# A change to a kernel

A Trainium2 kernel in raw Bass. Each change is traced through the code before it is run; then its result is given, and at the end why.

## The inputs

From the reference program:

~~~python
kernel_name = 'mk_seq_preln_d1_jaxref_r8_267e6a'
~~~

The reference program's inputs, by name, type and shape:

~~~text
L0_attn_x: float32 [32, 256, 128]
L0_attn_Wz: float32 [128, 128]
L0_attn_bz: float32 [128]
L0_attn_Wh: float32 [128, 128]
L0_attn_bh: float32 [128]
L0_ffn_ln_g: float32 [128]
L0_ffn_ln_b: float32 [128]
L0_ffn_abel_w: float32 [128, 128]
L0_ffn_abel_b: float32 [128]
L0_ffn_gate_w_moe: float32 [128, 8]
L0_ffn_gate_b_moe: float32 [8]
L0_ffn_w1: float32 [8, 128, 512]
L0_ffn_b1: float32 [8, 512]
L0_ffn_w2: float32 [8, 512, 128]
L0_ffn_b2: float32 [8, 128]
L0_ffn_gens: float32 [3, 128, 128]
L0_ffn_mix_w: float32 [256, 1]
L0_ffn_mix_b: float32 [1]
~~~

## The kernel

This version passes the check below. Parts that the changes do not touch are left out, as marked.

~~~python
from contextlib import ExitStack
import concourse.bass as bass
from concourse import mybir
F32 = mybir.dt.float32
F16 = mybir.dt.float16
BF16 = mybir.dt.bfloat16
I32 = mybir.dt.int32
U32 = mybir.dt.uint32
ALU = mybir.AluOpType
ACT = mybir.ActivationFunctionType
AX = mybir.AxisListType
P = 128
EPS = 1e-5
A_GUARD = 1e-8
WSCALE = 256.0
MAGIC = float(0x5F3759DF)
def gru_moe_block(nc, x, wz, bz, wh, bh, ln_g, ln_b, abel_w, abel_b, gate_w, gate_b,
                  w1, b1, w2, b2, gens, mix_w, mix_b, out):
    B, T, D = x.shape
    E, _, DF = w1.shape
    NROT = gens.shape[0]
    assert D == P and T % P == 0 and DF % P == 0
    TOK = B * T
    NT = TOK // P
    CT = 4
    NCH = NT // CT
    CW = CT * P
    BPC = CW // T
    FB = DF // P
    NP = E * (E - 1) // 2
    HT = 2
    TS = HT * P
    REGION = TOK + TS
    SPARE = NP * REGION
    NS = TOK // TS + NP - 1
    ROW = P + 5
    W_LO, W_HI, SCALE_R, MEAN_R, TOKEN = P, P + 1, P + 2, P + 3, P + 4
    NX = 4
    RB = 4
    NG = -(-NS // RB)
    XT = NT // NX
    SQUARINGS = NCH - 2 * RB
    assert NS + RB <= P and TOK % TS == 0 and NCH % RB == 0
# ... lines 44 to 47 left out
    slots = nc.dram_tensor("slots", [SPARE + TS, ROW], F32).ap()
    ctx = ExitStack()
    with ctx:
        def sb(name, shape, dt=F32):
            return ctx.enter_context(nc.sbuf_tensor(name, shape, dt))
        def sem(name):
            return ctx.enter_context(nc.semaphore(name))
        bank = [ctx.enter_context(nc.psum_tensor(f"bank{i}", [P, 512], F32)) for i in range(8)]
        ident = sb("ident", [P, P])
        ident2 = sb("ident2", [P, P])
        tri = sb("tri", [P, P], BF16)
        ones_b = sb("ones_b", [P, P], BF16)
        ones_f = sb("ones_f", [1, P])
        ones_h = sb("ones_h", [2, P], F16)
        pair_no = sb("pair_no", [P, NP])
        pad_base = sb("pad_base", [P, NP])
        lo_tab = sb("lo_tab", [P, NP])
        hi_tab = sb("hi_tab", [P, NP])
# ... lines 66 to 68 left out
        zero_row = sb("zero_row", [P, HT, ROW])
# ... lines 70 to 75 left out
        beta_c = sb("beta_c", [P, 2])
        aw_n = sb("aw_n", [P, P])
        ab_r = sb("ab_r", [1, P])
# ... lines 79 to 81 left out
        b1_n = sb("b1_n", [E * FB, P])
        w2_n = sb("w2_n", [P, E * FB, P])
        b2_n = sb("b2_n", [E, P])
        mix_r = sb("mix_r", [1, 2 * P + 1])
# ... lines 86 to 93 left out
        ab_hl = sb("ab_hl", [2, P], F16)
        ab_s = sb("ab_s", [2, P])
        ab_h = sb("ab_h", [2, P], F16)
        ab_l = sb("ab_l", [2, P])
        w1_hi = sb("w1_hi", [P, E, DF], F16)
        w1_lo = sb("w1_lo", [P, E, DF], F16)
        b1_t = sb("b1_t", [P, E * FB])
        b1_s = sb("b1_s", [P, E * FB])
        w2_hi = sb("w2_hi", [P, E * FB, P], F16)
        w2_lo = sb("w2_lo", [P, E * FB, P], F16)
        b2_t = sb("b2_t", [P, E, 2])
        b2_s = sb("b2_s", [2, E * P])
        b2_h = sb("b2_h", [2, E * P], F16)
        b2_l = sb("b2_l", [2, E * P])
        b2_hl = sb("b2_hl", [2, E * P], F16)
        mix_b_all = sb("mix_b_all", [P, 2 * P + 1])
        mixb_h = sb("mixb_h", [P, 1])
# ... lines 111 to 117 left out
        rot = sb("rot", [P, P])
# ... lines 119 to 134 left out
        h_row = sb("h_row", [P, CW])
        x1 = sb("x1", [P, CT, P])
        rows = [sb(f"rows{i}", [P, CT, ROW]) for i in range(RB)]
        y2_t = sb("y2_t", [P, CW])
# ... lines 139 to 146 left out
        gaps = sb("gaps", [P, CT])
        th = sb("th", [P, CT])
        pr1 = sb("pr1", [P, CT])
        pair = sb("pair", [P, CT])
        hot = sb("hot", [P, CT, NP], BF16)
        hsum = sb("hsum", [P, NP])
        carry = sb("carry", [P, NP], BF16)
        rsel = sb("rsel", [P, CT, NP])
        rank = sb("rank", [P, CT])
        pos = [sb(f"pos{i}", [P, CT], I32) for i in range(RB)]
        pad_at = sb("pad_at", [1, NP], I32)
        cnt_i = sb("cnt_i", [P, 2, NP], I32)
        pl = sb("pl", [P, 6, NP])
        pc = sb("pc", [P, 8])
        plan_f = sb("plan_f", [P, 3])
# ... lines 162 to 164 left out
        x_hi = [sb(f"x_hi{i}", [P, TS], F16) for i in range(2)]
        x_lo = [sb(f"x_lo{i}", [P, TS], F16) for i in range(2)]
        h_hi = [[sb(f"h_hi{k}{i}", [P, FB, TS], F16) for i in range(2)] for k in range(2)]
        h_lo = [[sb(f"h_lo{k}{i}", [P, FB, TS], F16) for i in range(2)] for k in range(2)]
# ... lines 169 to 178 left out
        h_f = [in_x(FB * HT).rearrange("p (f s) d -> p f (s d)", f=FB) for k in range(2)]
# ... lines 180 to 184 left out
        w2_t = [in_x(FB) for i in range(2)]
        w2_f = [in_x(FB) for i in range(2)]
# ... lines 187 to 190 left out
        w2_in = sem("w2_in")
# ... lines 192 to 200 left out
        f_copied = sem("f_copied")
        rot_psum = sem("rot_psum")
        rot_ready = sem("rot_ready")
        w1_s_done = sem("w1_s_done")
        w1_hi_done = sem("w1_hi_done")
        w1_ready = sem("w1_ready")
        w2t_psum = sem("w2t_psum")
        w2t_copied = sem("w2t_copied")
        w2r_psum = sem("w2r_psum")
        w2r_copied = sem("w2r_copied")
# ... lines 211 to 217 stand in the diff
        xn_ready = sem("xn_ready")
        xt_psum = sem("xt_psum")
        xt_ready = sem("xt_ready")
        u_psum = sem("u_psum")
        v_psum = sem("v_psum")
        tneg_ready = sem("tneg_ready")
        hcand_ready = sem("hcand_ready")
# ... lines 225 to 227 left out
        h_psum = sem("h_psum")
        h_copied = sem("h_copied")
        x1_ready = sem("x1_ready")
# ... lines 231 to 234 left out
        y2t_psum = sem("y2t_psum")
        y2t_ready = sem("y2t_ready")
        lg_psum = sem("lg_psum")
# ... lines 238 to 240 left out
        gap_ready = sem("gap_ready")
        th_ready = sem("th_ready")
        hot_ready = sem("hot_ready")
        carry_ready = sem("carry_ready")
        rank_psum = sem("rank_psum")
        rank_done = sem("rank_done")
        rank_sum = sem("rank_sum")
# ... lines 248 to 254 stand in the diff
        plan_psum = sem("plan_psum")
        plan_ready = sem("plan_ready")
        row_in = [sem(f"row_in{i}") for i in range(RB)]
        x_psum = sem("x_psum")
        xhi_ready = sem("xhi_ready")
        xlo_ready = sem("xlo_ready")
        up_psum = [sem(f"up_psum{k}") for k in range(2)]
# ... lines 262 to 279 left out
        def after(eng, s, n):
            if not isinstance(n, int) or n > 0:
                eng.wait_ge(s, n)
        def wait_apart(eng, *waits):
            waits = [(s, n if isinstance(n, int) else eng.to_reg(n)) for s, n in waits]
            eng.wait_ge(consts, CONSTS)
            for s, n in waits:
                after(eng, s, n)
# ... lines 288 to 296 left out
        def load_experts(eng, table, group):
            table.clear()
            _, v = nc.values_load_multi_w_load_instructions(
                plan_e[:, bass.ds(group, 1), :].rearrange("p a n -> p (a n)"), engines=[eng], min_val=0, max_val=E - 1,
# ... lines 301 to 303 left out
        def known(j, n):
            return j if isinstance(j, int) else None
# ... lines 306 to 329 left out
        BIAS = 9
        NEWTON1 = NEWTON + 2
        ROUTE = 11
        CONSTS = 19 + 2 * NP
# ... lines 334 to 336 left out
        PLAN = 15
        @block.sync
        def _(sp):
            for dst, src in ((wz_n[:], wz), (wh_n[:], wh), (bz_c[:], bz.rearrange("(p a) -> p a", a=1)),
                             (bh_c[:], bh.rearrange("(p a) -> p a", a=1))):
                sp.dma_start(dst, src).then_inc(attn_in, 16)
            sp.dma_start(a_1.rearrange("p (g d) -> p g d", g=NROT), gens.rearrange("g p d -> p g d")).then_inc(gens_in, 16)
            def load_x(c):
                sp.dma_start(x_all[:, c * XT:(c + 1) * XT, :], x_tiles[:, c * XT:(c + 1) * XT, :]).then_inc(x_in[c], 16)
            load_x(0)
            for dst, src in (
                (g_c[:], ln_g.rearrange("(p a) -> p a", a=1)),
                (beta_c[:, 0:1], ln_b.rearrange("(p a) -> p a", a=1)),
                (beta_c[:, 1:2], ln_b.rearrange("(p a) -> p a", a=1)),
                (aw_n[:], abel_w), (ab_r[:], abel_b.rearrange("(a n) -> a n", a=1)),
                (gw_n[:], gate_w), (gb_r[:], gate_b.rearrange("(a n) -> a n", a=1)),
                (b1_n[:], b1.rearrange("e (f p) -> (e f) p", p=P)), (b2_n[:], b2),
                (mix_r[:, 0:2 * P], mix_w.rearrange("n a -> a n")),
                (mix_r[:, 2 * P:2 * P + 1], mix_b.rearrange("(a n) -> a n", a=1)),
            ):
                sp.dma_start(dst, src).then_inc(small_in, 16)
            for c in range(1, NX):
                load_x(c)
            sp.dma_start(w1_n[:], w1.rearrange("e d f -> d e f")).then_inc(w1_in, 16)
            sp.dma_start(w2_n[:].rearrange("p (e f) d -> p e f d", e=E),
                         w2.rearrange("e (f p) d -> p e f d", p=P)).then_inc(w2_in, 16)
            sp.wait_ge(consts, CONSTS)
            sp.dma_start(slots[SPARE:SPARE + TS, :].rearrange("(s p) r -> p s r", p=P), zero_row[:]).then_inc(spare_in, 16)
            sp.wait_ge(spare_in, 16)
            sp.wait_ge(pads_ready, 1)
# ... lines 367 to 384 stand in the diff
            n = [0]
            def done(ins):
                n[0] += 1
                ins.then_inc(consts, 1)
            done(pool.memset(ident[:], 0.0))
            done(pool.memset(ident2[:], 0.0))
            done(pool.memset(tri[:], 1.0))
            done(pool.memset(ones_b[:], 1.0))
            done(pool.memset(ones_f[:], 1.0))
            done(pool.memset(ones_h[:], 1.0))
            done(pool.memset(row_sel[:], 0.0))
            done(pool.memset(zero_row[:], 0.0))
            done(pool.memset(pl[:, 5, :], 1.0))
            done(pool.memset(carry[:], 0.0))
            pool.wait_ge(consts, n[0])
            done(pool.memset(zero_row[:, :, TOKEN:TOKEN + 1], float(TOK)))
            done(pool.affine_select(out=ident[:], in_=ident[:], compare_op=ALU.not_equal, fill=1.0,
# ... lines 402 to 409 left out
            done(pool.iota(pair_no[:], pattern=[[1, NP]], base=0, channel_multiplier=0, **exact))
            done(pool.iota(pad_base[:], pattern=[[REGION, NP]], base=0, channel_multiplier=0, **exact))
# ... lines 412 to 417 left out
            def step(i, half, par, quarter, slot):
                ii = known(i, 0)
                if ii is None or ii < NCH:
                    pool.wait_ge(h_copied, i + 1)
                    after(pool, y2_ready, i)
                    pool.tensor_tensor(x1[:].rearrange("p t d -> p (t d)"), h_row[:],
                                       x_all[:, bass.ds(i * CT, CT), :].rearrange("p t d -> p (t d)"),
                                       ALU.add).then_inc(x1_ready, 1)
                if ii is None:
                    pool.wait_ge(w1_hi_done, i - RB + 1)
                    ex = bass.ds(i - RB, 1)
                    pool.tensor_tensor(w1_lo[:, ex, :].rearrange("p a n -> p (a n)"), w1_s[par],
                                       w1_hi[:, ex, :].rearrange("p a n -> p (a n)"), ALU.subtract).then_inc(w1_ready, 1)
                if ii is None or ii >= 2:
                    wait_apart(pool, (pos_ready, i - 1))
                    s = (slot - 2) % RB
                    for t in range(CT):
                        pool.indirect_dma_start(
                            out=slots, out_offset=bass.IndirectOffsetOnAxis(ap=pos[s][:, t:t + 1], axis=0),
                            in_=rows[s][:, t, :], in_offset=None).then_inc(scattered[s], 16)
            walk(pool, step, NCH, RB)
            def tile(j, half, par, quarter, slot):
                jj = known(j, 0)
                if jj is None or jj >= 2:
                    after(pool, stored[par], 16 * HT * (half - 1))
# ... lines 443 to 448 left out
                    for h in range(HT):
                        pool.indirect_dma_start(
                            out=out_rows, out_offset=bass.IndirectOffsetOnAxis(ap=tok_i[par][:, h:h + 1], axis=0),
                            in_=fin[par][:, h, :], in_offset=None, bounds_check=TOK - 1, oob_is_err=False,
                        ).then_inc(stored[par], 16)
                if jj is None or 1 <= jj <= NS:
                    pool.wait_ge(dot_ready, j)
                    after(pool, part_done, j - 1)
                    pool.tensor_tensor(diff, cat[1 - par][:, :, P:2 * P], cat[1 - par][:, :, 0:P],
                                       ALU.subtract).then_inc(diff_ready, 1)
            walk(pool, tile, NS, RB)
            for k, s in enumerate(stored):
                pool.wait_ge(s, 16 * HT * ((NS + 1 - k) // 2))
        @block.scalar
        def _(act):
# ... lines 464 to 470 left out
            done(act.mul(nbz[:], bz_c[:], -0.5))
            act.wait_ge(prep_pe, 1)
            done(act.copy(wzh_t[:].rearrange("p a b -> p (a b)"), bank[0][:, 0:2 * P]))
            act.wait_ge(prep_pe, 2)
            done(act.copy(a_1t, bank[1][:, 0:RG]))
            act.wait_ge(prep_pe, 3)
            done(act.copy(a_2, bank[1][:, 0:RG]))
            done(act.copy(a_2t, bank[2][:, 0:RG]))
            act.wait_ge(prep_pe, 4)
            done(act.copy(a_3, bank[3][:, 0:RG]))
            done(act.mul(a_4t, bank[4][:, 0:RG], 1.0 / 24.0))
            def normalize(i, par):
                after(act, xt_psum, i - 1)
                for t in range(CT):
                    c = i * CT + t
# ... lines 486 to 495 stand in the diff
                act.wait_ge(v_psum, i + 1)
# ... lines 497 to 504 stand in the diff
            done(act.copy(gb_all[:], bank[7][:, 0:E]))
            assert n[0] == ACT_PREP
            act.wait_ge(prep_pe, PE_PREP)
            act.copy(emt[0][:], bank[7][:, 0:RG]).then_inc(sq_copied, 1)
# ... lines 509 to 515 stand in the diff
                    normalize(i + 2, par)
# ... lines 517 to 522 stand in the diff
                    act.copy(emt[1 - par][:], bank[7][:, 0:RG]).then_inc(sq_copied, 1)
                    ex = bass.ds(i - RB, 1)
                    act.wait_ge(x1_ready, i)
                    act.activation(w1_s[par], w1_n[:, ex, :].rearrange("p a n -> p (a n)"), ACT.Identity,
                                   scale=g256[:, 0:1]).then_inc(w1_s_done, 1)
                    act.wait_ge(w1_s_done, i - RB + 1)
# ... lines 529 to 565 stand in the diff
                    if e >= 1:
                        act.wait_ge(w2r_psum, e)
                    act.copy(w2_t[(e + 1) % 2].rearrange("p f d -> p (f d)"), bank[(3, 0)[(e + 1) % 2]][:])\
                       .then_inc(w2t_copied, 1)
                act.wait_ge(w2r_psum, e + 1)
# ... lines 571 to 577 stand in the diff
                jj = known(j, 0)
                if slot == 0 and (jj is None or jj < NS):
                    load_experts(mybir.EngineType.Activation, experts, quarter)
                def up(k):
                    e = experts[slot][k]
                    after(act, hlo_ready[k], j)
                    for f in range(FB):
                        if f % 2 == 0:
                            act.wait_ge(up_psum[k], 2 * j + f // 2 + 1)
                        ins = act.activation(h_f[k][:, f, :], bank[1 + 2 * k + f // 2][:, f % 2 * TS:(f % 2 + 1) * TS],
                                             ACT.Gelu, bias=b1_s[:, bass.ds(e * FB + f, 1)], scale=1.0 / WSCALE)
                        if f % 2:
                            ins.then_inc(h_ready[k], 1)
                if jj == 0:
                    act.wait_ge(x_psum, 1)
                    act.copy(x_hi[0][:], bank[0][:, 0:TS]).then_inc(xhi_ready, 1)
                if jj is None or jj < NS:
                    up(0)
                if jj is None or jj >= 2:
                    act.wait_ge(dot_ready, j - 1)
                    act.activation(tg[:], dot[par][:], ACT.Tanh, bias=mixb_h[:], scale=0.5).then_inc(tg_ready, 1)
                if jj is None or jj < NS - 1:
                    act.wait_ge(x_psum, j + 2)
                    after(act, up_psum[1], 2 * j)
                    act.copy(x_hi[1 - par][:], bank[0][:, 0:TS]).then_inc(xhi_ready, 1)
                if jj is None or jj < NS:
                    up(1)
                    act.wait_ge(abel_psum, j + 1)
                    after(act, part_done, j - 1)
                    act.activation(cat[par][:, :, 0:P], bank[7][:, 0:TS].rearrange("p (s d) -> p s d", s=HT), ACT.Gelu,
                                   scale=1.0 / WSCALE).then_inc(abel_ready, 1)
                    act.wait_ge(h_ready[1], 2 * (j + 1))
                    after(act, down_psum[1], j - 1)
                    act.copy(h_hi[1][par][:], h_f[1]).then_inc(hhi_done[1], 1)
                    after(act, fin_ready, j - 1)
# ... lines 613 to 617 left out
            walk(act, tile, NS, RB)
        @block.tensor
        def _(pe):
# ... lines 621 to 624 left out
            def mm(o, lhs, rhs, start=True, stop=True):
                return pe.matmul(o, lhs, rhs, start=start, stop=stop)
            def g(t, k):
                return t[:, k * P:(k + 1) * P]
            pe.wait_ge(consts, CONSTS)
            pe.wait_ge(attn_in, 64)
            pe.transpose(bank[0][:, 0:P], wz_n[:], ident[:])
            done(pe.transpose(bank[0][:, P:2 * P], wh_n[:], ident[:]))
            pe.wait_ge(prep_dve, 1)
            for k in range(NROT):
                ins = pe.transpose(g(bank[1], k), g(a_1, k), ident[:])
            done(ins)
            pe.wait_ge(prep_act, 4)
            for k in range(NROT):
                mm(g(bank[1], k), g(a_1t, k), g(a_1, k))
                ins = mm(g(bank[2], k), g(a_1, k), g(a_1t, k))
            done(ins)
            pe.wait_ge(prep_act, 6)
            for k in range(NROT):
# ... lines 644 to 661 stand in the diff
                mm(g(bank[5], k), g(a_4t, k), g(q_s, k), stop=False)
                ins = mm(g(bank[5], k), ident[:], g(p_s, k), start=False)
            done(ins)
            pe.wait_ge(small_in, 16 * 11)
            pe.wait_ge(prep_dve, 8)
            mm(bank[7][:, 0:E], beta_all[:], gw_n[:], stop=False)
            done(mm(bank[7][:, 0:E], ones_f[:], gb_r[:], start=False))
            pe.wait_ge(sq_copied, 1)
            pe.wait_ge(prep_act, ACT_PREP)
            for k in range(NROT):
# ... lines 672 to 677 stand in the diff
                    mm(g(bank[5], k), g(et, k), g(e, k), stop=False)
                    mm(g(bank[5], k), ident2[:], g(e, k), start=False)
                    mm(g(bank[7], k), g(e, k), g(et, k), stop=False)
                    ins = mm(g(bank[7], k), ident2[:], g(et, k), start=False)
                ins.then_inc(sq_psum, 1)
            def first_two():
                e, et = em[SQUARINGS % 2], emt[SQUARINGS % 2]
                mm(g(bank[5], 0), g(et, 0), g(e, 1), stop=False)
                mm(g(bank[5], 0), ident[:], g(e, 0), start=False, stop=False)
                mm(g(bank[5], 0), ident[:], g(e, 1), start=False)
                mm(g(bank[5], 1), g(e, 1), g(et, 0), stop=False)
                mm(g(bank[5], 1), ident[:], g(et, 0), start=False, stop=False)
                mm(g(bank[5], 1), ident[:], g(et, 1), start=False).then_inc(f_psum, 1)
            def rotation():
                e = em[SQUARINGS % 2]
                mm(g(bank[5], 2), f_s[:, 1, :], g(e, 2), stop=False)
                mm(g(bank[5], 2), ident[:], f_s[:, 0, :], start=False, stop=False)
                mm(g(bank[5], 2), ident[:], g(e, 2), start=False, stop=False)
                mm(g(bank[5], 2), ident[:], ident[:], start=False).then_inc(rot_psum, 1)
            def step(i, half, par, quarter, slot):
                ii = known(i, 0)
                a = ii is None or ii < NCH
# ... lines 700 to 714 stand in the diff
                if ii is not None and NCH - RB <= ii < NCH:
                    pe.wait_ge(w1_in, 16)
                    k = ii - (NCH - RB)
                    for ex in range(k * E // RB, (k + 1) * E // RB):
                        for f in range(FB):
                            ins = mm(bank[7][:, 128 + ex * FB + f:129 + ex * FB + f], w1_n[:, ex, f * P:(f + 1) * P],
# ... lines 721 to 726 stand in the diff
                    after(pe, rank_done, i - 2)
                    r = bank[6][:, P:P + CT * NP]
                    mm(r, tri[:], hot[:].rearrange("p t n -> p (t n)"), stop=False)
                    r3 = r.rearrange("p (t n) -> p t n", t=CT)
                    for t in range(CT - 1):
                        mm(r3[:, t + 1:CT, :], ones_b[:],
                           hot[:, t:t + 1, :].broadcast_to([P, CT - 1 - t, NP]), start=False, stop=False)
                    mm(r3, ones_b[:], carry[:].rearrange("p (a n) -> p a n", a=1).broadcast_to([P, CT, NP]),
                       start=False).then_inc(rank_psum, 1)
                if b:
                    pe.wait_ge(y2_ready, i)
                    after(pe, y2t_ready, i - 1)
                    for t in range(CT):
                        ins = pe.transpose(g(bank[4], t), rows[(slot - 1) % RB][:, t, 0:P], ident[:])
                    ins.then_inc(y2t_psum, 1)
                if a:
                    pe.wait_ge(scan_done, i + 1)
                    after(pe, h_copied, i)
# ... lines 745 to 750 stand in the diff
                    after(pe, rank_done, i - 1)
                    for t in range(CT):
                        ins = mm(bank[6][:, t * E:(t + 1) * E], g(y2_t, t), gw[:])
                    ins.then_inc(lg_psum, 1)
# ... lines 755 to 779 stand in the diff
                    pe.wait_ge(bias_copied, 1)
                if ex >= 2:
                    pe.wait_ge(w2r_copied, ex - 1)
                for f in range(FB):
                    ins = mm(g(bank[(4, 1)[ex % 2]], f), w2_t[ex % 2][:, f, :], rot[:])
# ... lines 785 to 794 stand in the diff
                if slot == 0:
                    load_experts(mybir.EngineType.PE, experts, quarter)
                def turn(j, slot, n):
                    pe.wait_ge(row_in[slot], 16 * n)
                    after(pe, xlo_ready, j)
                    for h in range(HT):
                        ins = pe.transpose(bank[0][:, h * P:(h + 1) * P], srow[slot][:, h, 0:P], ident[:])
                    ins.then_inc(x_psum, 1)
                def up(k):
                    e = experts[slot][k]
                    pe.wait_ge(xlo_ready, j + 1)
                    for f in range(FB):
                        if f % 2 == 0:
                            after(pe, h_ready[k], 2 * j - 1 + f // 2)
                        o = bank[1 + 2 * k + f // 2][:, f % 2 * TS:(f % 2 + 1) * TS]
                        hi = w1_hi[:, bass.ds(e, 1), f * P:(f + 1) * P].rearrange("p a n -> p (a n)")
                        lo = w1_lo[:, bass.ds(e, 1), f * P:(f + 1) * P].rearrange("p a n -> p (a n)")
# ... lines 812 to 816 left out
                def down(k):
                    e = experts[slot - 1][k]
                    pe.wait_ge(hlo_ready[k], j)
                    after(pe, ylo_done if k == 0 else nonabel_ready, j - 1)
                    for f in range(FB):
                        at = bass.ds(e * FB + f, 1)
                        hi, lo = (w[:, at, :].rearrange("p a n -> p (a n)") for w in (w2_hi, w2_lo))
# ... lines 824 to 828 left out
                    for h in range(HT):
                        ins = mm(g(bank[5 + k], h), ones_h[:], b2_hl[:, bass.ds(e * P, P)], start=False, stop=(h == HT - 1))
                    ins.then_inc(down_psum[k], 1)
                here = jj is None or jj < NS
                prev = jj is None or 1 <= jj <= NS
                if jj == 0:
                    turn(0, 0, 1)
                if here:
                    up(0)
                    after(pe, abel_ready, j)
                    for h in range(HT):
                        o, part_h = g(bank[7], h), slice(h * P, (h + 1) * P)
                        mm(o, x_hi[par][:, part_h], aw_hi[:], stop=False)
                        mm(o, x_hi[par][:, part_h], aw_lo[:], start=False, stop=False)
# ... lines 843 to 848 stand in the diff
                    turn(j + 1, (slot + 1) % RB, quarter + (slot + 1) // RB + 1)
                if here:
                    up(1)
                if prev:
                    down(1)
            walk(pe, tile, NS, RB)
        @block.vector
        def _(dve):
# ... lines 857 to 860 left out
            def rows_split(dst, hi, lo, src, k):
                nc.vector.tensor_copy(hi, src).then_inc(bias_step, 1)
                dve.wait_ge(bias_step, k + 1)
                nc.vector.scalar_tensor_tensor(lo, src, 1.0, hi, ALU.mult, ALU.subtract).then_inc(bias_step, 1)
                dve.wait_ge(bias_step, k + 2)
                nc.vector.tensor_scalar(lo, lo, row_sel[:, 1:2], None, ALU.mult).then_inc(bias_step, 1)
                dve.wait_ge(bias_step, k + 3)
                nc.vector.scalar_tensor_tensor(dst, hi, row_sel[:, 0:1], lo, ALU.mult, ALU.add).then_inc(bias_step, 1)
# ... lines 869 to 883 left out
            def scales(first, last):
                at = slice(first, last)
                dve.wait_ge(stat0, m[0])
                stat(nc.vector.tensor_scalar(nw0[:, 0, at], mv0[:, at, 1], EPS, None, ALU.add))
                base_count = m[0]
                rsqrt(dve, nw0[:, :, at], stat0, base_count, lambda: dve.wait_ge(stat0, base_count))
                m[0] += NEWTON
                dve.wait_ge(stat0, m[0])
                stat(nc.vector.scalar_tensor_tensor(shift0[:, at], mv0[:, at, 0], -1.0, nw0[:, 1, at], ALU.mult, ALU.mult))
# ... lines 893 to 899 left out
            id3 = ident[:].rearrange("p (a d) -> p a d", a=1).broadcast_to([P, NROT, P])
# ... lines 901 to 909 left out
            done(nc.vector.tensor_copy(beta_all[:], beta_c[:, 0:1].broadcast_to([P, P])))
            done(nc.vector.tensor_scalar(g256[:], g_c[:], WSCALE, None, ALU.mult))
            dve.wait_ge(prep_dve, 9)
            done(nc.vector.tensor_scalar(aw_hi[:], aw_n[:], g256[:, 0:1], None, ALU.mult))
            stats(1)
            dve.wait_ge(prep_dve, 10)
            done(nc.vector.scalar_tensor_tensor(aw_lo[:], aw_n[:], g256[:, 0:1], aw_hi[:], ALU.mult, ALU.subtract))
            assert n[0] == DVE_PREP
            def scan_inputs(i):
# ... lines 919 to 922 left out
                dve.wait_ge(hcand_ready, i + 1)
                nc.vector.scalar_tensor_tensor(bneg[:], omz[:], 1.0, hcand[:], ALU.subtract, ALU.mult).then_inc(ab_done, 1)
            scan_inputs(0)
            def step(i, half, par, quarter, slot):
                ii = known(i, 0)
                a = ii is None or ii < NCH
                b = ii is None or 1 <= ii <= NCH
                c = ii is None or ii >= 2
# ... lines 931 to 933 left out
                if c:
                    if ii == 2:
                        dve.wait_ge(prep_act, ACT_PREP)
                    dve.wait_ge(lg_psum, i - 1)
# ... lines 938 to 949 left out
                if b:
                    dve.wait_ge(x1_ready, i)
# ... lines 952 to 972 left out
                if c:
                    dve.wait_ge(route, r1 + 7)
                    nc.vector.scalar_tensor_tensor(gaps[:], sgn[:], -0.5, gap[:], ALU.add, ALU.mult).then_inc(gap_ready, 1)
# ... lines 976 to 1000 left out
                def one_hot():
                    dve.wait_ge(route, r1 + 10)
                    nc.vector.tensor_tensor(
                        hot[:], pair_no[:].rearrange("p (a n) -> p a n", a=1).broadcast_to([P, CT, NP]),
                        pair[:].rearrange("p (t a) -> p t a", a=1).broadcast_to([P, CT, NP]), ALU.is_equal).then_inc(hot_ready, 1)
# ... lines 1006 to 1019 left out
                if b:
                    newton_step(2)
                    after(dve, scattered[(slot - 1) % RB], 16 * CT * (quarter if slot else quarter - 1))
                    nc.vector.tensor_copy(rb[:, :, MEAN_R], mv1[:, :, 0])
                    nc.vector.tensor_copy(rb[:, :, TOKEN], tok_no[:, bass.ds((i - 1) * CT, CT)])
# ... lines 1025 to 1032 left out
                if a:
                    dve.wait_ge(ab_done, 2 * (i + 1))
                    after(dve, h_psum, i - 1)
                    for k in range(BPC):
                        at = slice(k * T, (k + 1) * T)
                        ins = nc.vector.tensor_tensor_scan(hseq[par][:, at], acoef[:, at], bneg[:, at], 0.0,
                                                           ALU.mult, ALU.subtract)
                    ins.then_inc(scan_done, 1)
                if ii is not None and ii < NX - 2:
                    stats(ii + 2)
                    if ii == NX - 3:
# ... lines 1044 to 1048 left out
                if c:
                    dve.wait_ge(rank_psum, i - 1)
                    nc.vector.tensor_tensor(rsel[:].rearrange("p t n -> p (t n)"), hot[:].rearrange("p t n -> p (t n)"),
                                            bank[6][:, P:P + CT * NP], ALU.mult).then_inc(rank_done, 1)
                    dve.wait_ge(route, r1 + 11)
                    nc.vector.tensor_tensor(carry[:], carry[:], hsum[:], ALU.add).then_inc(carry_ready, 1)
                    dve.wait_ge(th_ready, i - 1)
                    nc.vector.tensor_scalar(rc[:, :, W_LO], th[:], 0.5 / WSCALE, 0.5 / WSCALE, ALU.mult, ALU.add)
                    nc.vector.tensor_scalar(rc[:, :, W_HI], th[:], -0.5 / WSCALE, 0.5 / WSCALE, ALU.mult, ALU.add)
                    dve.wait_ge(rank_done, i - 1)
                    nc.vector.tensor_reduce(rank[:], rsel[:], AX.X, ALU.add).then_inc(rank_sum, 1)
                    dve.wait_ge(rank_sum, i - 1)
                    nc.vector.scalar_tensor_tensor(pos[(slot - 2) % RB][:], pair[:], float(REGION), rank[:],
# ... lines 1062 to 1076 stand in the diff
            link(nc.vector.tensor_scalar(cnt_i[:, 1, :], cnt_i[:, 0, :], TS.bit_length() - 1, None, ALU.logical_shift_right))
            link(nc.vector.tensor_scalar(tiles, cnt_i[:, 1, :], 1.0, None, ALU.max))
            link(nc.vector.tensor_tensor_scan(upto, ones_np, tiles, 0.0, ALU.mult, ALU.add))
            link(nc.vector.tensor_tensor(first, upto, tiles, ALU.subtract))
            link(nc.vector.tensor_scalar(at_or_after, first, part_no[:, 0:1], None, ALU.is_le))
            nc.vector.tensor_reduce(p_no, at_or_after, AX.X, ALU.add)
            link(nc.vector.tensor_tensor(tmp, at_or_after, first, ALU.mult))
# ... lines 1084 to 1087 left out
            nc.vector.tensor_tensor(used, part_no[:], upto[:, NP - 1:NP], ALU.is_lt)
            nc.vector.tensor_tensor(within, part_no[:], p_first, ALU.subtract)
            link(nc.vector.tensor_tensor(tmp, at_or_after, hi_tab[:], ALU.mult))
            nc.vector.tensor_reduce(plan_f[:, 0:1], tiles, AX.X, ALU.add)
            nc.vector.tensor_reduce(plan_f[:, 1:2], tmp, AX.X, ALU.add)
            link(nc.vector.tensor_scalar(within, within, float(TS), float(-SPARE), ALU.mult, ALU.add))
            link(nc.vector.scalar_tensor_tensor(within, p_no, float(REGION), within, ALU.mult, ALU.add))
            link(nc.vector.tensor_tensor(within, within, used, ALU.mult))
            link(nc.vector.tensor_scalar(plan_f[:, 2:3], within, float(SPARE), None, ALU.add))
            assert k[0] == PLAN
            dve.wait_ge(plan_psum, 1)
            W = RB + 1
            nc.vector.tensor_copy(plan_e[:, 0, :], bank[6][0:1, 0:2 * W + 2])
            nc.vector.tensor_copy(plan_row[:], bank[6][0:1, 2 * P:3 * P]).then_inc(plan_step, 1)
            dve.wait_ge(plan_step, PLAN + 1)
            for q in range(2):
                src = bank[6][0:1, q * P:q * P + NG * RB]
                nc.vector.tensor_copy(plan_e[:, 1:NG + 1, q * W], src.rearrange("p (g k) -> p g k", k=RB)[:, :, RB - 1])
                ins = nc.vector.tensor_copy(plan_e[:, :, q * W + 1:(q + 1) * W],
# ... lines 1107 to 1123 stand in the diff
                prev = jj is None or 1 <= jj <= NS
                def split(k):
                    if k == 0:
                        dve.wait_ge(h_ready[0], 2 * (j + 1))
                        after(dve, down_psum[0], j - 1)
                        nc.vector.tensor_copy(h_hi[0][par][:], h_f[0]).then_inc(hhi_done[0], 1)
                    dve.wait_ge(hhi_done[k], j + 1)
                    nc.vector.tensor_tensor(h_lo[k][par][:], h_f[k], h_hi[k][par][:], ALU.subtract)\
                      .then_inc(hlo_ready[k], 1)
                def low_x(j, par):
                    dve.wait_ge(xhi_ready, j + 1)
                    nc.vector.tensor_tensor(x_lo[par][:], bank[0][:, 0:TS], x_hi[par][:], ALU.subtract).then_inc(xlo_ready, 1)
                if jj == 0:
# ... lines 1137 to 1144 left out
                if jj is None or jj >= 2:
                    dve.wait_ge(tg_ready, j - 1)
                    nc.vector.tensor_scalar(gate[:], tg[:], 0.5, 0.5, ALU.mult, ALU.add).then_inc(gate_done, 1)
                if jj is None or jj < NS - 1:
                    after(dve, up_psum[1], 2 * j)
                    low_x(j + 1, 1 - par)
                if jj is None or jj >= 2:
                    dve.wait_ge(gate_done, j - 1)
                    dve.wait_ge(diff_ready, j - 1)
                    after(dve, fin_ready, j - 2)
# ... lines 1155 to 1160 left out
                if prev:
# ... lines 1162 to 1168 left out
                    for h in range(HT):
                        ins = nc.vector.tensor_tensor_reduce(prod[:, h, :], both[:, h, :], mix_b_all[:, 0:2 * P], 1.0, 0.0,
# ... lines 1171 to 1174 left out
            walk(dve, tile, NS, RB)
# ... lines 1176 to 1193 left out
~~~

## The check

Each version is built for the chip and then run in the instruction-level simulator with its race detector on. The run must end, and the outputs must be finite and agree with the reference within bounds. A version can fail by a data race, a semaphore race, a deadlock, NaN or inf, wrong values, a read of memory that it has not written, or a refusal by the build. The simulator fills memory that was never written with NaN and refuses most reads of bytes that still belong to an earlier tile.

## Change 1, to the kernel above

~~~diff
--- before.py
+++ after.py
@@ -211,7 +211,6 @@
         w2_hi_done = sem("w2_hi_done")
         w2_ready = sem("w2_ready")
         bt_psum = sem("bt_psum")
-        bt_copied = sem("bt_copied")
         bias_psum = sem("bias_psum")
         bias_copied = sem("bias_copied")
         bias_step = sem("bias_step")
@@ -248,7 +247,7 @@
         stat0 = sem("stat0")
         pos_ready = sem("pos_ready")
         scattered = [sem(f"scattered{i}") for i in range(RB)]
-        pads_in = sem("pads_in")
+        pads_in = [sem(f"pads_in{i}") for i in range(2)]
         counts_psum = sem("counts_psum")
         pads_ready = sem("pads_ready")
         plan_step = sem("plan_step")
@@ -367,18 +366,23 @@
             _, pads = nc.values_load_multi_w_load_instructions(
                 pad_at[:], engines=[mybir.EngineType.SP], min_val=0, max_val=SPARE - TS,
                 skip_runtime_bounds_check_because="a bucket holds at most TOK of its TOK + TS rows")
-            for at in pads:
-                sp.dma_start(slots[bass.ds(at, TS), :].rearrange("(s p) r -> p s r", p=P), zero_row[:]).then_inc(pads_in, 16)
-            sp.wait_ge(plan_ready, 1)
+            def pad(some, done):
+                for at in some:
+                    sp.dma_start(slots[bass.ds(at, TS), :].rearrange("(s p) r -> p s r", p=P), zero_row[:]).then_inc(done, 16)
+                sp.wait_ge(done, 16 * len(some))
+            pad(pads[0:RB], pads_in[0])
             for s in scattered:
                 sp.wait_ge(s, 16 * CT * NCH // RB)
-            sp.wait_ge(pads_in, 16 * NP)
+            sp.wait_ge(plan_ready, 1)
             def step(j, half, par, quarter, slot):
-                if known(j, 0) is not None and j >= NS:
+                jj = known(j, 0)
+                if jj is not None and jj >= NS:
                     return
                 at = sp.value_load(plan_row[:, bass.ds(j, 1)], min_val=0, max_val=SPARE)
                 after(sp, tok_ready, j - RB + 1)
                 sp.dma_start(srow[slot][:], slots[bass.ds(at, TS), :].rearrange("(s p) r -> p s r", p=P)).then_inc(row_in[slot], 16)
+                if jj == RB - 1:
+                    pad(pads[RB:], pads_in[1])
             walk(sp, step, NS, RB)
         @block.gpsimd
         def _(pool):
@@ -486,10 +490,11 @@
                     ins = act.activation(xn[par][:, t, :], x_all[:, bass.ds(c, 1), :].rearrange("p a d -> p (a d)"),
                                          ACT.Identity, bias=shift0[:, bass.ds(c, 1)], scale=nw0[:, 1, bass.ds(c, 1)])
                 ins.then_inc(xn_ready, 1)
-            def front(i):
+            def turned(i):
                 act.wait_ge(xt_psum, i + 1)
                 after(act, v_psum, i)
                 act.copy(x_t[:], bank[0][:]).then_inc(xt_ready, 1)
+            def projected(i):
                 act.wait_ge(u_psum, i + 1)
                 after(act, ab_done, 2 * i)
                 act.activation(tneg[:], bank[1][:], ACT.Tanh, bias=nbz[:], scale=-0.5).then_inc(tneg_ready, 1)
@@ -497,8 +502,10 @@
                 act.activation(hcand[:], bank[2][:], ACT.Identity, bias=bh_c[:]).then_inc(hcand_ready, 1)
             act.wait_ge(stat0, STAT_FIRST)
             normalize(0, 0)
-            front(0)
+            turned(0)
+            projected(0)
             normalize(1, 1)
+            turned(1)
             act.wait_ge(prep_pe, 5)
             act.copy(em[0][:], bank[5][:, 0:RG]).then_inc(sq_copied, 1)
             act.wait_ge(prep_pe, 6)
@@ -509,7 +516,7 @@
             def step(i, half, par, quarter, slot):
                 ii = known(i, 0)
                 if ii is None or ii < NCH - 1:
-                    front(i + 1)
+                    projected(i + 1)
                 if ii == XT // CT - 2:
                     act.wait_ge(stat0, STAT_ALL)
                 if ii is None or ii < NCH - 2:
@@ -517,6 +524,20 @@
                 if ii == RB - 1:
                     act.wait_ge(w1_in, 16)
                     act.wait_ge(prep_dve, 9)
+                if ii is None or ii >= 2:
+                    act.wait_ge(gap_ready, i - 1)
+                    after(act, pos_ready, i - 2)
+                    act.activation(th[:], gaps[:], ACT.Tanh).then_inc(th_ready, 1)
+                if ii is None or 1 <= ii <= NCH:
+                    act.wait_ge(y2t_psum, i)
+                    after(act, lg_psum, i - 1)
+                    act.copy(y2_t[:], bank[4][:]).then_inc(y2t_ready, 1)
+                if ii is None or ii < NCH:
+                    act.wait_ge(h_psum, i + 1)
+                    after(act, x1_ready, i)
+                    act.copy(h_row[:], bank[3][:]).then_inc(h_copied, 1)
+                if ii is None or ii < NCH - 2:
+                    turned(i + 2)
                 if ii is None:
                     act.wait_ge(sq_psum, i - RB + 1)
                     act.copy(em[1 - par][:], bank[5][:, 0:RG]).then_inc(sq_copied, 1)
@@ -529,37 +550,24 @@
                     act.copy(w1_hi[:, ex, :].rearrange("p a n -> p (a n)"), w1_s[par]).then_inc(w1_hi_done, 1)
                 if ii == NCH - RB:
                     act.wait_ge(f_psum, 1)
+                    act.copy(b1_t[:], bank[5][:, 384:384 + E * FB])
+                    for k in range(2):
+                        act.copy(b2_t[:, :, k], bank[5][:, 448:448 + E])
                     act.copy(f_s[:].rearrange("p a b -> p (a b)"), bank[5][:, 0:2 * P]).then_inc(f_copied, 1)
                 if ii == NCH - RB + 1:
                     act.wait_ge(rot_psum, 1)
                     act.copy(rot[:], bank[5][:, 2 * P:3 * P]).then_inc(rot_ready, 1)
-                if ii is None or ii >= 2:
-                    act.wait_ge(gap_ready, i - 1)
-                    after(act, pos_ready, i - 2)
-                    act.activation(th[:], gaps[:], ACT.Tanh).then_inc(th_ready, 1)
-                if ii is None or 1 <= ii <= NCH:
-                    act.wait_ge(y2t_psum, i)
-                    after(act, lg_psum, i - 1)
-                    act.copy(y2_t[:], bank[4][:]).then_inc(y2t_ready, 1)
-                if ii is None or ii < NCH:
-                    act.wait_ge(h_psum, i + 1)
-                    after(act, x1_ready, i)
-                    act.copy(h_row[:], bank[3][:]).then_inc(h_copied, 1)
+                if ii == NCH:
+                    act.wait_ge(bias_psum, 1)
+                    act.mul(ab_s[:], bank[5][0:2, 384:384 + P], WSCALE)
+                    for k in range(2):
+                        act.mul(b2_s[:, k * 512:(k + 1) * 512], bank[1 + k][0:2, :], WSCALE)
+                    act.copy(mix_b_all[:], bank[5][:, 0:2 * P + 1]).then_inc(bias_copied, 1)
+                    act.wait_ge(bias_copied, 1)
+                    act.mul(mixb_h[:], mix_b_all[:, 2 * P:2 * P + 1], 0.5)
             walk(act, step, NCH, RB)
-            act.wait_ge(bt_psum, 1)
-            act.copy(b1_t[:], bank[7][:, 160:160 + E * FB])
-            for k in range(2):
-                ins = act.copy(b2_t[:, :, k], bank[7][:, 192:192 + E])
-            ins.then_inc(bt_copied, 1)
             act.wait_ge(w2t_psum, 1)
             act.copy(w2_t[0].rearrange("p f d -> p (f d)"), bank[3][:]).then_inc(w2t_copied, 1)
-            act.wait_ge(bias_psum, 1)
-            act.mul(ab_s[:], bank[5][0:2, 384:384 + P], WSCALE)
-            for k in range(2):
-                act.mul(b2_s[:, k * 512:(k + 1) * 512], bank[1 + k][0:2, :], WSCALE)
-            act.copy(mix_b_all[:], bank[5][:, 0:2 * P + 1]).then_inc(bias_copied, 1)
-            act.wait_ge(bias_copied, 1)
-            act.mul(mixb_h[:], mix_b_all[:, 2 * P:2 * P + 1], 0.5)
             for e in range(E):
                 if e + 1 < E:
                     act.wait_ge(w2t_psum, e + 2)
@@ -571,7 +579,7 @@
                 if e >= 2:
                     act.wait_ge(w2_ready, e - 1)
                 act.mul(w2_f[e % 2].rearrange("p a b -> p (a b)"), bank[(4, 1)[e % 2]][:], WSCALE).then_inc(w2r_copied, 1)
-            act.wait_ge(bias_step, BIAS)
+            act.wait_ge(bias_step, 1)
             act.wait_ge(plan_ready, 1)
             experts = {}
             def tile(j, half, par, quarter, slot):
@@ -644,18 +652,20 @@
                 mm(g(bank[3], k), g(a_1t, k), g(a_2, k))
                 ins = mm(g(bank[4], k), g(a_2, k), g(a_2t, k))
             done(ins)
-            def front(i, par):
+            def turn(i, par):
                 pe.wait_ge(xn_ready, i + 1)
                 after(pe, xt_ready, i)
                 for t in range(CT):
                     ins = pe.transpose(g(bank[0], t), xn[par][:, t, :], ident[:])
                 ins.then_inc(xt_psum, 1)
+            def project(i):
                 pe.wait_ge(xt_ready, i + 1)
                 after(pe, tneg_ready, i)
                 mm(bank[1][:], wzh_t[:, 0, :], x_t[:]).then_inc(u_psum, 1)
                 after(pe, hcand_ready, i)
                 mm(bank[2][:], wzh_t[:, 1, :], x_t[:]).then_inc(v_psum, 1)
-            front(0, 0)
+            turn(0, 0)
+            project(0)
             pe.wait_ge(prep_act, 8)
             pe.wait_ge(prep_dve, 6)
             for k in range(NROT):
@@ -672,6 +682,11 @@
                 ins = pe.transpose(g(bank[7], k), g(em[0], k), ident[:])
             done(ins)
             assert n[0] == PE_PREP
+            turn(1, 1)
+            def w2_turn(ex):
+                for f in range(FB):
+                    ins = pe.transpose(g(bank[(3, 0)[ex % 2]], f), w2_n[:, ex * FB + f, :], ident[:])
+                ins.then_inc(w2t_psum, 1)
             def squaring(par):
                 e, et = em[par], emt[par]
                 for k in range(NROT):
@@ -700,15 +715,15 @@
                 b = ii is None or 1 <= ii <= NCH
                 c = ii is None or ii >= 2
                 if ii is None or ii < NCH - 1:
-                    front(i + 1, 1 - par)
+                    project(i + 1)
                 if ii is None:
                     pe.wait_ge(sq_copied, 2 * (i - RB + 1))
                     squaring(par)
                 if ii == NCH - RB:
                     pe.wait_ge(sq_copied, 2 * (SQUARINGS + 1))
+                    pe.transpose(bank[5][:, 384:384 + E * FB], b1_n[:], ident[0:E * FB, 0:E * FB])
+                    pe.transpose(bank[5][:, 448:448 + E], b2_n[:], ident[0:E, 0:E])
                     first_two()
-                    pe.transpose(bank[7][:, 160:160 + E * FB], b1_n[:], ident[0:E * FB, 0:E * FB])
-                    pe.transpose(bank[7][:, 192:192 + E], b2_n[:], ident[0:E, 0:E])
                 if ii == NCH - RB + 1:
                     pe.wait_ge(f_copied, 1)
                     rotation()
@@ -721,6 +736,17 @@
                                      beta_c[:, 0:1])
                     if ii == NCH - 1:
                         ins.then_inc(bt_psum, 1)
+                        pe.wait_ge(rot_ready, 1)
+                        pe.wait_ge(hcand_ready, NCH)
+                        for ex in range(E):
+                            mm(bank[1 + ex // 4][0:2, (ex % 4) * P:(ex % 4 + 1) * P], b2_t[:, ex, :], rot[:])
+                        mm(bank[5][:, 0:2 * P + 1], ones_f[:], mix_r[:])
+                        mm(bank[5][0:2, 384:384 + P], beta_c[:], aw_n[:], stop=False)
+                        mm(bank[5][0:2, 384:384 + P], ones_f[:, 0:2], ab_r[:], start=False).then_inc(bias_psum, 1)
+                if ii == NCH + 1:
+                    pe.wait_ge(w2_in, 16)
+                    w2_turn(0)
+                    w2_turn(1)
                 if c:
                     pe.wait_ge(hot_ready, i - 1)
                     after(pe, carry_ready, i - 2)
@@ -745,6 +771,8 @@
                     for t in range(CT):
                         ins = pe.transpose(g(bank[3], t), g(hseq[par], t), ident[:])
                     ins.then_inc(h_psum, 1)
+                if ii is None or ii < NCH - 2:
+                    turn(i + 2, par)
                 if b:
                     pe.wait_ge(y2t_ready, i)
                     after(pe, lg_copied, i - 1)
@@ -755,25 +783,8 @@
             walk(pe, step, NCH, RB)
             pe.wait_ge(carry_ready, NCH)
             pe.wait_ge(rank_done, NCH)
-            mm(bank[0][:, 0:NP], ones_b[:], carry[:]).then_inc(counts_psum, 1)
-            pe.wait_ge(w2_in, 16)
-            def w2_turn(ex):
-                for f in range(FB):
-                    ins = pe.transpose(g(bank[(3, 0)[ex % 2]], f), w2_n[:, ex * FB + f, :], ident[:])
-                ins.then_inc(w2t_psum, 1)
-            w2_turn(0)
-            pe.wait_ge(bt_copied, 1)
-            pe.wait_ge(rot_ready, 1)
-            for ex in range(E):
-                mm(bank[1 + ex // 4][0:2, (ex % 4) * P:(ex % 4 + 1) * P], b2_t[:, ex, :], rot[:])
-            mm(bank[5][:, 0:2 * P + 1], ones_f[:], mix_r[:])
-            mm(bank[5][0:2, 384:384 + P], beta_c[:], aw_n[:], stop=False)
-            mm(bank[5][0:2, 384:384 + P], ones_f[:, 0:2], ab_r[:], start=False).then_inc(bias_psum, 1)
-            pe.wait_ge(plan_step, PLAN)
-            for q in range(3):
-                ins = pe.transpose(bank[6][0:1, q * P:(q + 1) * P], plan_f[:, q:q + 1], ident[:])
-            ins.then_inc(plan_psum, 1)
-            w2_turn(1)
+            pe.wait_ge(bias_step, 1)
+            mm(bank[7][:, 0:NP], ones_b[:], carry[:]).then_inc(counts_psum, 1)
             for ex in range(E):
                 pe.wait_ge(w2t_copied, ex + 1)
                 if ex == 1:
@@ -785,10 +796,15 @@
                 ins.then_inc(w2r_psum, 1)
                 if ex + 2 < E:
                     w2_turn(ex + 2)
+                if ex == 1:
+                    pe.wait_ge(plan_step, PLAN)
+                    for q in range(3):
+                        ins = pe.transpose(bank[6][0:1, q * P:(q + 1) * P], plan_f[:, q:q + 1], ident[:])
+                    ins.then_inc(plan_psum, 1)
             pe.wait_ge(plan_ready, 1)
-            pe.wait_ge(w2_ready, E)
+            pe.wait_ge(w2r_copied, E)
             pe.wait_ge(w1_ready, E)
-            pe.wait_ge(bias_step, BIAS)
+            pe.wait_ge(bias_step, 5)
             experts = {}
             def tile(j, half, par, quarter, slot):
                 jj = known(j, 0)
@@ -843,6 +859,9 @@
                         mm(o, x_lo[par][:, part_h], aw_hi[:], start=False, stop=False)
                         ins = mm(o, ones_h[:], ab_hl[:], start=False)
                     ins.then_inc(abel_psum, 1)
+                if jj == 1:
+                    pe.wait_ge(w2_ready, E)
+                    pe.wait_ge(bias_step, BIAS)
                 if prev:
                     down(0)
                 if jj is None or jj < NS - 1:
@@ -1062,15 +1081,21 @@
                                                    ALU.mult, ALU.add).then_inc(pos_ready, 1)
                 if ii is None or ii < NCH - 1:
                     scan_inputs(i + 1)
+                if ii == NCH:
+                    dve.wait_ge(bt_psum, 1)
+                    dve.wait_ge(f_copied, 1)
+                    nc.vector.tensor_tensor(b1_s[:], bank[7][:, 128:128 + E * FB], b1_t[:], ALU.add).then_inc(bias_step, 1)
+                    dve.wait_ge(bias_copied, 1)
+                    rows_split(ab_hl[:], ab_h[:], ab_l[:], ab_s[:], 1)
             walk(dve, step, NCH, RB)
             k = [0]
             def link(ins):
                 k[0] += 1
                 ins.then_inc(plan_step, 1)
                 dve.wait_ge(plan_step, k[0])
-            counts = bank[0][:, 0:NP]
+            counts = bank[7][:, 0:NP]
             dve.wait_ge(counts_psum, 1)
-            nc.vector.tensor_tensor(pad_at[:], pad_base[0:1, :], bank[0][0:1, 0:NP], ALU.add).then_inc(pads_ready, 1)
+            nc.vector.tensor_tensor(pad_at[:], pad_base[0:1, :], bank[7][0:1, 0:NP], ALU.add).then_inc(pads_ready, 1)
             tiles, upto, first, at_or_after, tmp, ones_np = (pl[:, q, :] for q in range(6))
             p_no, p_first, used, within = pc[:, 0:1], pc[:, 1:2], pc[:, 2:3], pc[:, 3:4]
             link(nc.vector.tensor_scalar(cnt_i[:, 0, :], counts, float(TS - 1), None, ALU.add))
@@ -1107,17 +1132,13 @@
                                             bank[6][0:1, q * P:q * P + (NG + 1) * RB].rearrange("p (g k) -> p g k", k=RB))
             nc.vector.tensor_copy(plan_e[:, :, 2 * W:2 * W + 2], bank[6][0:1, 0:2 * (NG + 1)].rearrange("p (g k) -> p g k", k=2))\
               .then_inc(plan_ready, 1)
-            dve.wait_ge(bt_copied, 1)
-            nc.vector.tensor_tensor(b1_s[:], bank[7][:, 128:128 + E * FB], b1_t[:], ALU.add).then_inc(bias_step, 1)
-            dve.wait_ge(bias_copied, 1)
-            rows_split(ab_hl[:], ab_h[:], ab_l[:], ab_s[:], 1)
-            rows_split(b2_hl[:], b2_h[:], b2_l[:], b2_s[:], 5)
             for ex in range(E):
                 at = slice(ex * FB, (ex + 1) * FB)
                 dve.wait_ge(w2r_copied, ex + 1)
                 nc.vector.tensor_copy(w2_hi[:, at, :], w2_f[ex % 2]).then_inc(w2_hi_done, 1)
                 dve.wait_ge(w2_hi_done, ex + 1)
                 nc.vector.tensor_tensor(w2_lo[:, at, :], w2_f[ex % 2], w2_hi[:, at, :], ALU.subtract).then_inc(w2_ready, 1)
+            rows_split(b2_hl[:], b2_h[:], b2_l[:], b2_s[:], 5)
             def tile(j, half, par, quarter, slot):
                 jj = known(j, 0)
                 here = jj is None or jj < NS
~~~

### Trace

1. Hunks in the diff's order.
   - `bt_copied` is deleted and `pads_in` becomes two semaphores.
   - SP: pads are written in two groups, `pads[0:RB]` before the loads and `pads[RB:]` at `jj == RB - 1`.
   - ACT: `front` becomes `turned` (bank 0 to `x_t`) and `projected` (banks 1 and 2). The prologue gains `turned(1)` after `normalize(1, 1)`.
   - ACT step: `th`, `y2_t`, `h_row` and `turned(i + 2)` now precede the squaring copies. `b1_t`/`b2_t` come from bank 5 at `NCH - RB`, and the bias copies move to `ii == NCH`.
   - ACT before the tiles: it waits `bias_step` 1 instead of `BIAS`.
   - PE: `front` becomes `turn` and `project`. `turn(1, 1)` stands after `assert n[0] == PE_PREP`, and `w2_turn` is defined there.
   - PE step: bias matmuls at `NCH - 1`, `w2_turn(0)` and `w2_turn(1)` at `NCH + 1`, `turn(i + 2, par)` after the h transposes.
   - PE after the walk: counts go to bank 7, the plan transposes move into `ex == 1`, and some waits move to `jj == 1`.
   - DVE: `b1_s` and the `ab_hl` split move to `ii == NCH`, counts are read from bank 7, and the `b2_hl` split comes after the w2 loop.

2. Pads. Could a tile below RB read a bucket not yet padded? `tiles` is `max(..., 1.0)`, so every bucket owns at least one tile and tile j lies in bucket j or lower. Tiles 0 to 3 therefore read buckets 0 to 3 only. `pad(pads[0:RB], pads_in[0])` issues four DMAs and waits 64 before any load. Tile 4 is loaded after `pad(pads[RB:], pads_in[1])` has waited for its full count. The second group writes inside regions 4 and above, which loads 0 to 3 do not touch.

3. Bank 5 with the b1/b2 transposes. Columns 384 onward and 448 onward lie beside `first_two` in 0:256. The `start=True` in `first_two` clears written-bits over the bank, but the Trainium skill on PSUM says only bits are cleared and data stays. Nothing accumulates onto the transposes. `f_psum` is on a later matmul of the same engine, and matmuls complete in program order. The `f_copied` increment on ACT's following `f_s` copy covers the earlier copies, ACT being strict FIFO.

4. Bias matmuls at `NCH - 1`. Banks 1 and 2 are guarded by `pe.wait_ge(hcand_ready, NCH)`, bank 5 by `rot_ready`. The last `hcand_ready` comes from `projected(NCH - 1)` in ACT step `NCH - 2`, so that wait can be met. Bank 1 is later overwritten only after `bias_copied` at `ex == 1`.

5. Bank 7 counts. DVE reads 128:160 at `ii == NCH` and increments `bias_step` to 1. PE waits `bias_step` 1 before the counts matmul, so the two are ordered. In `bias_step`, `b1_s` gives 1, the `ab_hl` split ends at 5 and the `b2_hl` split at 9, equal to `BIAS`.

6. `w2_turn` at `NCH + 1`. Bank 3 was read for `h_row`: `h_copied` NCH leads through `x1_ready` NCH to `y2_ready` NCH, which PE waited on in step NCH. Bank 0's last read is `xt_ready` NCH, waited on in `project(NCH - 1)`.

7. Steady-state rotation of turned/projected. In step i ACT's `turned(i + 2)` waits `xt_psum` i+3 and `v_psum` i+2. PE in step i runs `project(i + 1)` (v_psum i+2) and later `turn(i + 2, par)` (xt_psum i+3). PE's `project(i + 1)` needs `xt_ready` i+2, produced in ACT step i-1, or by the prologue when i = 0. So step 0 depends on the prologue's `turned(1)`, whose order must be run by hand.

8. ACT prologue in order: `normalize(0, 0)`; `turned(0)` waits `xt_psum` 1; `projected(0)` waits `u_psum` 1 and `v_psum` 1; `normalize(1, 1)` raises `xn_ready` to 2; `turned(1)` executes `act.wait_ge(xt_psum, 2)`. Only after that come `act.wait_ge(prep_pe, 5)` and `act.copy(em[0][:], bank[5][:, 0:RG]).then_inc(sq_copied, 1)`.

9. PE prologue in order: `turn(0, 0)` raises `xt_psum` to 1; `project(0)`; the prep matmuls into bank 5 and then bank 7; `pe.wait_ge(sq_copied, 1)`; `pe.wait_ge(prep_act, ACT_PREP)`; the transposes of `em[0]` into bank 7; `done(ins)`; `assert n[0] == PE_PREP`; and only then `turn(1, 1)`, the sole source of the second `xt_psum` increment.

10. Does this close into a cycle? ACT stands at `xt_psum >= 2`, needing PE's `turn(1, 1)`. PE stands earlier, at `sq_copied >= 1`, needing ACT's `em[0]` copy, which ACT has behind its wait. Each engine's stream takes its waits in order, so neither passes.

11. Could another increment break it? `xt_psum` is incremented only in `turn`, and the other call sites are in the walk, after `turn(1, 1)`. For `sq_copied`, two prologue copies plus two per squaring give 2*(SQUARINGS + 1), exactly the total PE awaits at `NCH - RB`, so no unseen earlier increment is part of the count. `prep_act` ACT_PREP is a second link: `done(act.copy(gb_all...))` also follows `turned(1)` on ACT. In the version before, `front(1)` stood in ACT's step 0, after both prologue copies, so this cycle did not exist.

12. Remaining places. The plan transposes at `ex == 1` wait `plan_step` PLAN. DVE reaches that after `counts_psum`, without needing `w2_ready`, and ACT's first two `w2r_copied` need nothing from DVE; no second cycle appears there. The late `bias_step` and `w2_ready` waits at `jj == 1` stand before the first `down(0)`.

13. Weighing: the rest of the reordering closes on printed waits. The prologue cycle between ACT's `turned(1)` and PE's `wait_ge(sq_copied, 1)` does not depend on timing or data and is met before the first walk step. The forecast is a deadlock.

Verdict before the run: it deadlocks (chance of passing: 3 in 100).

### Result

The version deadlocked.

~~~text
DeadlockException: Deadlock detected!
simulate(): machine quiescent with 13 timeline(s) still parked — deadlock:
  Core 0: ACT waits for PE, PE waits for ACT.
  The program has branches, so an instruction said to be still to come may never run.
  Core 0: ACT is stuck at I-1118 (EventSemaphore, just before kernel.py:496): xt_psum (Sem134) is 1 and must be >= 2. PE I-2830 (Matmult, kernel.py:659) would add 1, but comes 8 instructions after I-2821, where PE is stuck; 10 more instructions would add to it.
  Core 0: PE is stuck at I-2821 (EventSemaphore, just before kernel.py:682): sq_copied (Sem115) is 0 and must be >= 1. ACT I-1121 (TensorCopy, kernel.py:510) would add 1, but comes 2 instructions after I-1118, where ACT is stuck; 9 m
~~~

## Trying a fix

Step 10 found it: ACT at line 496 needs `xt_psum` 2 from PE line 659, while PE at 682 needs `sq_copied` 1 from ACT line 510. `turned(1)` set it off; it must follow both prologue copies, which also covers step 11's `prep_act` link. The message is cut.

~~~diff
--- before.py
+++ after.py
@@ -506,5 +506,4 @@
             projected(0)
             normalize(1, 1)
-            turned(1)
             act.wait_ge(prep_pe, 5)
             act.copy(em[0][:], bank[5][:, 0:RG]).then_inc(sq_copied, 1)
@@ -514,4 +513,5 @@
             act.wait_ge(prep_pe, PE_PREP)
             act.copy(emt[0][:], bank[7][:, 0:RG]).then_inc(sq_copied, 1)
+            turned(1)
             def step(i, half, par, quarter, slot):
                 ii = known(i, 0)
~~~

ACT now makes the `em[0]`, `gb_all` and `emt[0]` copies before it asks for `xt_psum` 2. PE can finish its preparation and issue `turn(1, 1)`, whose waits on `xn_ready` 2 and `xt_ready` 1 are already met. `xt_ready` 2 still precedes step 0 of ACT. No count changes. The main risk is a second fault behind this one, such as overlapping storage in left-out lines once tiles start before `w2_ready`; the printed waits otherwise close, so a pass is likely. Chance of passing: 84 in 100.

The patched version passed the check.

The run confirms that the prologue cycle is gone and that no second fault showed in the simulator; the patched version was not run on a chip. The patch cures the fault by order alone. It gives up only the early place of `turned(1)` among the ACT prologue copies; the call still precedes step 0. The fix said that `turned(1)` must follow both prologue copies, which asks too much: it must follow the `em[0]` and `gb_all` copies, but PE reaches `turn(1, 1)` without waiting for the `emt[0]` copy, so a place between `gb_all` and `emt[0]` would also break the cycle (untested). Moving `turn(1, 1)` on PE ahead of `pe.wait_ge(sq_copied, 1)` is another place to mend, untested.

## Why change 1 failed

The rule comes from the code: each engine takes its waits in stream order, and a semaphore rises only when its incrementing instruction runs. Before the change, ACT's `front(1)` ran in step 0, after both prologue copies.

A chip would hang too (not run): the Trainium skill on debugging hangs names an unsatisfiable set of semaphore waits as a cause.

The trace in hindsight. Steps 8 to 10 decided it, and they hold: they set the two prologues side by side.

Step 6 rests on left-out lines for the `y2_ready` increment. Step 11's second link through `ACT_PREP` is real in the code, but the message names only the first wait that holds PE.

The pass of the patched version settles, for the simulator only, the doubts closed in steps 2 to 6 and 12: pad order, reuse of banks 5 and 7, the `bias_step` counts, and the plan transposes at `ex == 1`.

To carry over. When a call that waits is moved earlier in an engine's stream, or the call that satisfies it is moved on another engine, list each engine's waits and increments in stream order and check that no wait precedes an increment which is needed, directly or through other engines, before that wait can be satisfied.
